# A change to a kernel

A Trainium2 kernel in Tile for eight cores. Each change is traced through the code before it is run; then its result is given, and at the end why.

## The inputs

From the reference program:

~~~python
kernel_name = 'mk_conv_preact_d1_conv_nchw64_f793cb'
~~~

The reference program's inputs, by name, type and shape, before any split over the cores:

~~~text
x: bfloat16 [8, 64, 224, 224]
L0_conv_W_id: bfloat16 [64, 64, 3, 3]
L0_conv_b_id: bfloat16 [64]
L0_conv_W_dl: bfloat16 [64, 64]
L0_conv_b_dl: bfloat16 [64]
L0_conv_W_al: bfloat16 [64, 64]
L0_conv_b_al: bfloat16 [64]
L0_conv_W1_low: bfloat16 [4, 64]
L0_conv_W2_low: bfloat16 [64, 4]
L0_conv_W_dh: bfloat16 [192, 192]
L0_conv_b_dh: bfloat16 [192]
L0_conv_W_ah: bfloat16 [192, 192]
L0_conv_b_ah: bfloat16 [192]
L0_conv_W1_high: bfloat16 [12, 192]
L0_conv_W2_high: bfloat16 [192, 12]
L0_conv_W_enc: bfloat16 [64, 256, 3, 3]
L0_conv_b_enc: bfloat16 [64]
~~~

## The kernel

This version passes the check below.

~~~python
import numpy as np
import ml_dtypes
import concourse.bass as bass
import concourse.tile as tile
from concourse import mybir
from concourse.libnrt import (
    PhysicalAddress,
    get_dma_mask_from_physical,
    logical_to_physical_core_id,
)
BF = mybir.dt.bfloat16
F32 = mybir.dt.float32
ALU = mybir.AluOpType
ACTF = mybir.ActivationFunctionType
AX = mybir.AxisListType
NC = 8
H = W = 224
C = 64
RS = H // NC
HALF = RS // 2
NK = HALF // 2
GN_N = 2 * H * W
EPS = 1e-5
DEC_LO = [-0.07576571478927333, -0.02963552764599851, 0.49761866763201545, 0.8037387518059161, 0.29785779560527736, -0.09921954357684722, -0.012603967262037833, 0.0322231006040427]
DEC_HI = [-0.0322231006040427, -0.012603967262037833, 0.09921954357684722, 0.29785779560527736, -0.8037387518059161, 0.49761866763201545, 0.02963552764599851, -0.07576571478927333]
MX = [0, 0, 6, 0, 0, 1, 1, 4, 5, 1, 3, 0, 0, 0, 3, 2]
MY = [0, 1, 0, 5, 2, 0, 2, 0, 0, 6, 0, 4, 6, 3, 5, 2]
def input_shard_spec():
    return {}
def _dilate(f, d):
    g = np.zeros((len(f) - 1) * d + 1)
    g[::d] = f
    return g
def _tables():
    base = np.convolve(_dilate(DEC_LO, 1), _dilate(DEC_LO, 2))
    gL = np.convolve(base, _dilate(DEC_LO, 4))
    gH = np.convolve(base, _dilate(DEC_HI, 4))
    n = H
    circ = {}
    for name, g in (("L", gL), ("H", gH)):
        m = np.zeros((n, n))
        for k, v in enumerate(g):
            m[np.arange(n), (np.arange(n) + k) % n] += v
        circ[name] = m
    def basis(u):
        b = np.cos(np.pi * u * (np.arange(n) + 0.5) / n) / np.sqrt(n)
        return b * np.sqrt(2.0) if u != 0 else b
    bs = np.stack([basis(u * 32) for u in range(7)], axis=1)
    proj = np.concatenate([circ["L"].T @ bs, circ["H"].T @ bs], axis=1)
    f = np.zeros((NC, 80, 2, 2, 74))
    for r in range(NC):
        for q in range(40):
            for par in range(2):
                rel = 2 * q + par if q < 39 else -2 + par
                for g in range(2):
                    dst = f[r, 40 * g + q, par, g]
                    for rho in range(30):
                        k = rel + 1 - rho
                        row = RS * r - 1 + rho
                        if 0 <= k < len(gL) and 0 <= row < H:
                            dst[2 * rho] = gL[k]
                            dst[2 * rho + 1] = gH[k]
                    if 0 <= rel < RS:
                        dst[60:74] = proj[RS * r + rel]
    ind = np.zeros((NC, 10, 4, W))
    for r in range(NC):
        for t, row in enumerate((RS * r, RS * r + 5, RS * r + 5, RS * r + RS - 1)):
            for dy in range(3):
                for dx in range(3):
                    for w in range(W):
                        ind[r, dy * 3 + dx, t, w] = 0 <= row + dy - 1 < H and 0 <= w + dx - 1 < W
            ind[r, 9, t, :] = 1
    hm = np.ones((NC, 128, 2))
    hm[0, :, 0] = 0
    hm[NC - 1, :, 1] = 0
    wf = np.zeros((112, 2, 462))
    for h in range(2):
        rows = slice(112 * h, 112 * h + 112)
        wf[:, h, 0:224] = circ["L"].T[rows]
        wf[:, h, 224:448] = circ["H"].T[rows]
        wf[:, h, 448:462] = proj[rows]
    psum = proj.sum(axis=0)
    d8 = (np.outer(psum, psum) / NC).reshape(2, 7, 2, 7).transpose(0, 2, 1, 3).reshape(196)
    dsum = np.array([bs[:, MX[g]].sum() * bs[:, MY[g]].sum() for g in range(16)])
    mask = np.zeros((49, 256))
    cf = np.zeros((128, 420))
    for o in range(256):
        g = o // 4 if o < 64 else (o - 64) // 12
        mask[MX[g] * 7 + MY[g], o] = 1
        if o < 64:
            cf[o, 384] = dsum[g]
        else:
            cf[(o - 64) % 96, 385 + (o - 64) // 96] = dsum[g]
    cf[:, 0:128] = np.kron(np.eye(64), np.ones((2, 2))) / GN_N
    for i in range(2):
        for c in range(64):
            for j in range(2):
                cf[i * 64 + c, 128 + 128 * i + j * 64 + c] = 1
    cf[:, 387] = 1.0
    gains = {"L": gL.sum(), "H": gH.sum()}
    for half, hh in enumerate("LH"):
        for kt, ww in enumerate("LH"):
            cf[64 * half : 64 * half + 64, 388 + kt] = -gains[hh] * gains[ww]
    for p in range(9):
        cf[p, 390 + p] = 1.0
    for p in range(128):
        cf[p, 400 + p % 2] = 1.0
        cf[p, 402 + p % 4] = 1.0
    cg = np.zeros((64, 452))
    cg[:, 0:196] = d8[None, :]
    cg[0:49, 196:452] = mask
    bf = ml_dtypes.bfloat16
    return dict(
        pf=f.reshape(NC, 80, 296).astype(bf),
        pi=ind.reshape(NC, 10, 896).astype(bf),
        hm=hm.astype(np.float32),
        wf=wf.reshape(112, 924).astype(bf),
        cf=cf.astype(np.float32),
        cg=cg.astype(np.float32),
        cb=np.eye(128).astype(bf),
    )
def kernel(tc, ins, outs):
    nc = tc.nc
    P = {k.replace("L0_conv_", ""): v for k, v in ins.items()}
    x = ins["x"]
    out = outs[0]
    T = _tables()
    dram = {k: nc.inline_tensor(v, name="tab_" + k) for k, v in T.items()}
    groups = [list(range(NC))]
    PE = nc.tensor
    V = nc.vector
    S = nc.scalar
    G = nc.gpsimd
    ET = mybir.EngineType
    from contextlib import ExitStack
    with ExitStack() as es:
        es.enter_context(tc.manual_schedule(engines={ET.PE, ET.Activation, ET.DVE, ET.SP, ET.Pool}))
        cp = es.enter_context(tc.sbuf_pool(name="cp", bufs=1))
        pA = es.enter_context(tc.psum_pool(name="pA", bufs=2))
        pB = es.enter_context(tc.psum_pool(name="pB", bufs=2))
        pC = es.enter_context(tc.psum_pool(name="pC", bufs=2))
        pid = nc.sync.partition_id()
        X = [cp.tile([128, 30, W], BF, name=f"X{p}") for p in range(4)]
        S1 = cp.tile([112, 2, 74, 64], BF, name="S1")
        bands = cp.tile([128, 30, 2, W], BF, name="bands")
        E = cp.tile([128, NK, 448], BF, name="E")
        cfT = cp.tile([128, 420], F32, name="cfT")
        cgT = cp.tile([64, 452], F32, name="cgT")
        cbT = cp.tile([128, 128], BF, name="cbT")
        pfT = cp.tile([128, 296], BF, name="pfT")
        indT = cp.tile([128, 4, W], BF, name="indT")
        hmT = cp.tile([128, 2], F32, name="hmT")
        wfT = cp.tile([112, 924], BF, name="wfT")
        junk = cp.tile([128, 10, W], BF, name="junk")
        x0s = ExitStack()
        x0p = x0s.enter_context(tc.sbuf_pool(name="x0p", bufs=1))
        x0 = x0p.tile([128, 32, 2, W], BF, name="x0")
        WidN = x0p.tile([64, 576], BF, name="WidN")
        WencN = x0p.tile([64, 2304], BF, name="WencN")
        WalN = cp.tile([64, 64], BF, name="WalN")
        WahN = x0p.tile([96, 2, 192], BF, name="WahN")
        WdlN = cp.tile([64, 64], BF, name="WdlN")
        WdhN = x0p.tile([96, 2, 192], BF, name="WdhN")
        W1lN = cp.tile([4, 64], BF, name="W1lN")
        W1hN = cp.tile([12, 192], BF, name="W1hN")
        W2lN = cp.tile([64, 4], BF, name="W2lN")
        W2hN = cp.tile([96, 2, 12], BF, name="W2hN")
        bvec = cp.tile([128, 8], BF, name="bvec")
        Bt = cp.tile([128, 64], BF, name="Bt")
        wz = cp.tile([128, 512], BF, name="wz")
        V.memset(wz[:], 0.0)
        splits = ((0, 9), (9, 15), (15, 24), (24, 32))
        G.dma_start(out=WidN[:], in_=P["W_id"][:, :, :, :].rearrange("o c a b -> o (c a b)"))
        G.dma_start(out=WencN[:], in_=P["W_enc"][:, :, :, :].rearrange("o c a b -> o (c a b)"))
        V.memset(pfT[64:128], 0.0)
        for i, (c0, c1) in enumerate(splits):
            (V if i < 2 else G).memset(x0[64:128, c0:c1].rearrange("p a b c -> p (a b c)").bitcast(F32), 0.0)
        V.memset(Bt[:], 0.0)
        V.memset(bvec[:], 0.0)
        V.memset(indT[:], 0.0)
        ident = cbT
        S.dma_start(out=cbT[:], in_=dram["cb"][:, :])
        pid_a = nc.scalar.partition_id()
        dummy = cp.tile([1, 1], F32, name="dummy")
        xv = x[:, :, :, :].rearrange("b c (r q two) w -> b r q c two w", r=NC, two=2)
        xr = x[:, :, :, :].rearrange("b c (r h) w -> b c r h w", r=NC)
        nb1 = (pid + 1) % NC
        nb7 = (pid + 7) % NC
        def load_rows(p, a, b):
            nc.sync.dma_start(
                out=X[p][:, 1 + a : 1 + b, :],
                in_=xr[2 * p : 2 * p + 2, :, bass.ds(pid, 1), a:b].rearrange("b c o h w -> (b c) (o h) w"),
            )
        def load_halo(p):
            nc.sync.dma_start(
                out=X[p][:, 0:1, :],
                in_=xr[2 * p : 2 * p + 2, :, bass.ds(nb7, 1), 27:28].rearrange("b c o h w -> (b c) (o h) w"),
            )
            nc.sync.dma_start(
                out=X[p][:, 29:30, :],
                in_=xr[2 * p : 2 * p + 2, :, bass.ds(nb1, 1), 0:1].rearrange("b c o h w -> (b c) (o h) w"),
            )
        def load_x0(blk, lo, n, q0, c0, c1, g, eng):
            eng.dma_start(
                out=x0[40 * g + lo : 40 * g + lo + n, c0:c1, :, :],
                in_=xv[0, bass.ds(blk, 1), q0 : q0 + n, 32 * g + c0 : 32 * g + c1].rearrange("o q c t w -> (o q) c t w"),
            )
        def load_x0s(c0, c1, g, eng=nc.sync, p=None):
            p = pid if p is None else p
            load_x0(p, 0, 14, 0, c0, c1, g, eng)
            load_x0((p + 1) % NC, 14, 14, 0, c0, c1, g, eng)
            load_x0((p + 2) % NC, 28, 11, 0, c0, c1, g, eng)
        load_x0s(0, 9, 0)
        load_x0s(0, 9, 1, S, pid_a)
        load_x0(nb7, 39, 1, 13, 0, 32, 0, nc.sync)
        load_x0((pid_a + 7) % NC, 39, 1, 13, 0, 32, 1, S)
        nc.sync.dma_start(out=pfT[0:80, :], in_=dram["pf"][bass.ds(pid, 1), :, :].rearrange("o p e -> (o p) e"))
        S.dma_start(out=WdlN[:], in_=P["W_dl"][:, :])
        S.dma_start(out=WdhN[:], in_=P["W_dh"][:, :].rearrange("(k p) c -> p k c", k=2))
        S.activation(dummy[:], wz[0:1, 0:1], ACTF.Sqrt)
        load_rows(0, 0, 14)
        for g in range(2):
            load_x0s(9, 15, g)
        load_rows(0, 14, 28)
        nc.sync.dma_start(out=cfT[:, 0:128], in_=dram["cf"][:, 0:128])
        for g in range(2):
            load_x0s(15, 24, g)
        for g in range(2):
            load_x0s(24, 32, g)
        nc.sync.dma_start(out=wfT[:], in_=dram["wf"][:, :])
        nc.sync.dma_start(out=cgT[:], in_=dram["cg"][:, :])
        nc.sync.dma_start(out=cfT[:, 128:420], in_=dram["cf"][:, 128:420])
        nc.sync.dma_start(out=hmT[:], in_=dram["hm"][bass.ds(pid, 1), :, :].rearrange("o p e -> (o p) e"))
        load_halo(0)
        nc.sync.dma_start(out=WalN[:], in_=P["W_al"][:, :])
        nc.sync.dma_start(out=WahN[:], in_=P["W_ah"][:, :].rearrange("(k p) c -> p k c", k=2))
        nc.sync.dma_start(out=indT[0:10], in_=dram["pi"][bass.ds(pid, 1), :, :].rearrange("o p (a b) -> (o p) a b", a=4))
        def load_pair(p):
            load_rows(p, 0, 14)
            load_rows(p, 14, 28)
            load_halo(p)
        G.dma_start(out=W1lN[:], in_=P["W1_low"][:, :])
        G.dma_start(out=W1hN[:], in_=P["W1_high"][:, :])
        G.dma_start(out=W2lN[:], in_=P["W2_low"][:, :])
        G.dma_start(out=W2hN[:], in_=P["W2_high"][:, :].rearrange("(k p) c -> p k c", k=2))
        col = lambda nm, a, b: P[nm][a:b].rearrange("(p one) -> p one", one=1)
        G.dma_start(out=bvec[0:64, 1:2], in_=col("b_dl", 0, 64))
        G.dma_start(out=bvec[0:96, 2:3], in_=col("b_dh", 0, 96))
        G.dma_start(out=bvec[0:96, 3:4], in_=col("b_dh", 96, 192))
        G.dma_start(out=bvec[0:64, 0:1], in_=col("b_id", 0, 64))
        G.dma_start(out=bvec[64:128, 0:1], in_=col("b_id", 0, 64))
        G.dma_start(out=bvec[0:64, 4:5], in_=col("b_al", 0, 64))
        G.dma_start(out=bvec[0:96, 5:6], in_=col("b_ah", 0, 96))
        G.dma_start(out=bvec[0:96, 6:7], in_=col("b_ah", 96, 192))
        G.dma_start(out=Bt[9:10, :], in_=P["b_enc"][:].rearrange("(one p) -> one p", one=1))
        Gm = cfT[:, 0:128]
        Rm = [cfT[:, 128:256], cfT[:, 256:384]]
        DCOL = cfT[0:96, 384:387]
        ONE = cfT[:, 387:388]
        NGAIN = cfT[:, 388:390]
        I9 = cfT[0:9, 390:399]
        SEL2 = cfT[:, 400:402]
        SEL4 = cfT[:, 402:406]
        D8 = cgT[:, 0:196]
        MASK = cgT[0:49, 196:452]
        def warm(n):
            for _ in range(n):
                ps = pC.tile([128, 512], F32, name="psWm", tag="c")
                PE.matmul(ps[:], wz[:, 0:128], wz[:], start=True, stop=True)
        W1T = cp.tile([96, 3, 12], BF, name="W1T")
        W2T = cp.tile([12, 3, 96], BF, name="W2T")
        WdT = cp.tile([64, 4, 192], BF, name="WdT")
        Wt = cp.tile([128, 9, 64], BF, name="Wt")
        WencT = x0p.tile([96, 3, 9, 64], BF, name="WencT")
        id2 = cp.tile([128, 64], BF, name="id2")
        bv = cp.tile([128, 8], F32, name="bv")
        bdD = cp.tile([96, 3], F32, name="bdD")
        V.memset(W1T[:], 0.0)
        V.memset(W2T[:], 0.0)
        V.memset(WencT[64:96, 0], 0.0)
        spl = ((0, 5), (5, 9))
        def bank(name, pool=pC, tag="c"):
            return pool.tile([128, 8, 64], F32, name=name, tag=tag)
        def id_transposes(s):
            t0, t1 = spl[s]
            ps = bank("psW")
            for t in range(t0, t1):
                for hh in range(2):
                    PE.matmul(ps[64 * hh : 64 * hh + 64, t - t0, :], WidN[:, t::9], ident[0:64, 0:64], start=True, stop=True)
            S.copy(Wt[:, t0:t1], ps[:, 0 : t1 - t0, :])
        def enc_transposes(blk, s, copy):
            k0, kn = ((0, 64), (64, 96), (160, 96))[blk]
            t0, t1 = spl[s]
            ps = bank("psE", pA, "a")
            for t in range(t0, t1):
                PE.matmul(ps[0:kn, t - t0, :], WencN[:, 9 * k0 + t : 9 * (k0 + kn) : 9], ident[0:64, 0:64], start=True, stop=True)
            return lambda: copy(WencT[0:kn, blk, t0:t1], ps[0:kn, 0 : t1 - t0, :])
        def wd_transposes():
            ps = pC.tile([128, 512], F32, name="psM", tag="c")
            PE.matmul(ps[0:64, 0:64], WdlN[:], ident[0:64, 0:64], start=True, stop=True)
            for k in range(2):
                PE.matmul(ps[0:64, 192 + 96 * k : 288 + 96 * k], WdhN[:, k, 0::3], ident[0:96, 0:96], start=True, stop=True)
            S.copy(WdT[:, 0, 0:64], ps[0:64, 0:64])
            S.copy(WdT[:, 1, :], ps[0:64, 192:384])
            ps = pC.tile([128, 512], F32, name="psM", tag="c")
            for b in range(1, 3):
                for k in range(2):
                    PE.matmul(ps[0:64, 192 * (b - 1) + 96 * k : 192 * (b - 1) + 96 * k + 96], WdhN[:, k, b::3], ident[0:96, 0:96], start=True, stop=True)
            S.copy(WdT[:, 2:4, :], ps[0:64, 0:384].rearrange("p (a b) -> p a b", a=2))
        def mlp_transposes():
            ps = pA.tile([128, 512], F32, name="psM", tag="a")
            PE.matmul(ps[0:64, 0:4], W1lN[:], ident[0:4, 0:4], start=True, stop=True)
            for k in range(2):
                PE.matmul(ps[0:96, 12 + 12 * k : 24 + 12 * k], W1hN[:, 96 * k : 96 * k + 96], ident[0:12, 0:12], start=True, stop=True)
            PE.matmul(ps[0:4, 64:128], W2lN[:], ident[0:64, 0:64], start=True, stop=True)
            for k in range(2):
                PE.matmul(ps[0:12, 128 + 96 * k : 224 + 96 * k], W2hN[:, k, :], ident[0:96, 0:96], start=True, stop=True)
            mlp_ps.append(ps)
        mlp_ps = []
        st = cp.tile([128, 4, 2], F32, name="st")
        sa = cp.tile([128, 4, 2], F32, name="sa")
        bn = cp.tile([128, 4, 14, 6], F32, name="bn")
        mv = cp.tile([128, 4, 3], F32, name="mv")
        def stat_v(p, q):
            V.bn_stats(bn[:, p, q], X[p][:, 1 + 2 * q : 3 + 2 * q, :].rearrange("p a b -> p (a b)"))
        def stat_a(p, na):
            src = X[p][:, 29 - na : 29, :]
            S.activation(junk[:, 0:na], src, ACTF.Square, accum_out=sa[:, p, 1:2])
            S.activation(junk[:, 0:na], src, ACTF.Identity, accum_out=sa[:, p, 0:1])
        def stat_end(p, na):
            nd = RS - na
            V.bn_aggr(mv[:, p, 0:2], bn[:, p, 0 : nd // 2])
            V.scalar_tensor_tensor(mv[:, p, 2:3], mv[:, p, 0:1], mv[:, p, 0:1], mv[:, p, 1:2], ALU.mult, ALU.add)
            if na:
                V.scalar_tensor_tensor(st[:, p, 0:1], mv[:, p, 0:1], float(nd * W), sa[:, p, 0:1], ALU.mult, ALU.add)
                V.scalar_tensor_tensor(st[:, p, 1:2], mv[:, p, 2:3], float(nd * W), sa[:, p, 1:2], ALU.mult, ALU.add)
            else:
                V.tensor_scalar(st[:, p, :], mv[:, p, 0:3:2], float(nd * W), None, ALU.mult)
        def allgather(dst, src):
            with tc.collective(replica_groups=groups, sems=1, shared_outs=[dst]) as cc:
                inc = cc.remote_dma_broadcast_einops(dst, src, remote_sem=cc.sems[0], repeat="R v e -> S (R v) e")
                cc.wait_inc(cc.sems[0], inc, acquire=[dst])
        def exchange(p0, n):
            nv = 2 * n
            ps = pC.tile([128, 512], F32, name="psX", tag="c")
            PE.matmul(ps[0:nv, 0:128], st[:, p0 : p0 + n, :].rearrange("p a b -> p (a b)"), Gm, start=True, stop=True)
            mine = cp.tile([nv, 128], F32, name=f"mine{p0}")
            V.tensor_copy(mine[:], ps[0:nv, 0:128])
            every = cp.tile([8 * nv, 128], F32, name=f"every{p0}")
            allgather(every[:], mine[:])
            return every
        mean = cp.tile([128, 5], F32, name="mean")
        rstd = cp.tile([128, 5], F32, name="rstd")
        sdv = cp.tile([128, 5], F32, name="sdv")
        shift = cp.tile([128, 5], F32, name="shift")
        cbias = cp.tile([128, 2, 4], F32, name="cbias")
        Wc = cp.tile([128, 4, 64], BF, name="Wc")
        edge = cp.tile([128, 4, 4], F32, name="edge")
        oneb = cp.tile([128, 1], BF, name="oneb")
        def affine(ps, cols, n, after=None):
            src = ps[:, 0 : 2 * n].rearrange("p (a b) -> p a b", b=2)
            sc = cp.tile([128, 2, n], F32, name=f"sc{cols.start}")
            dm = mean[:, cols]
            V.tensor_copy(dm, src[:, :, 0])
            V.tensor_tensor(sc[:, 0], dm, dm, ALU.mult)
            V.tensor_tensor(sc[:, 1], src[:, :, 1], sc[:, 0], ALU.subtract)
            V.tensor_scalar(sc[:, 1], sc[:, 1], 0.0, EPS, ALU.max, ALU.add)
            S.activation(sdv[:, cols], sc[:, 1], ACTF.Sqrt)
            if after:
                after()
            V.reciprocal(rstd[:, cols], sdv[:, cols])
            V.scalar_tensor_tensor(shift[:, cols], dm, -1.0, rstd[:, cols], ALU.mult, ALU.mult)
        def fold(p0, n):
            sl = slice(p0, p0 + n)
            ps2 = pC.tile([128, 512], F32, name="psR2", tag="c")
            for i in range(2):
                PE.matmul(ps2[:, 4 * i : 4 * i + n], Rm[i], mean[:, sl], start=True, stop=True)
            V.tensor_scalar(cbias[:, :, sl], ps2[:, 0:8].rearrange("p (a b) -> p a b", a=2)[:, :, 0:n], bv[:, 0:1], None, ALU.add)
        def fold_w(p0, n):
            for p in range(p0, p0 + n):
                V.scalar_tensor_tensor(Wc[:, p, :], id2[:], sdv[:, p : p + 1], Wt[:, 4, :], ALU.mult, ALU.add)
        def norm_halo(p, eng=V):
            for e in range(2):
                V.tensor_tensor(edge[:, p, 2 * e : 2 * e + 1], rstd[:, p : p + 1], hmT[:, e : e + 1], ALU.mult)
                V.tensor_tensor(edge[:, p, 2 * e + 1 : 2 * e + 2], shift[:, p : p + 1], hmT[:, e : e + 1], ALU.mult)
                row = 29 * e
                eng.tensor_scalar(X[p][:, row, :], X[p][:, row, :], edge[:, p, 2 * e : 2 * e + 1], edge[:, p, 2 * e + 1 : 2 * e + 2], ALU.mult, ALU.add)
        def norm(p, a, b, eng=V):
            eng.tensor_scalar(X[p][:, a:b, :], X[p][:, a:b, :], rstd[:, p : p + 1], shift[:, p : p + 1], ALU.mult, ALU.add)
        fv = pfT[:].rearrange("p (a b) -> p a b", a=2)
        S1e = [S1[:, h].rearrange("p k (g c) -> p c g k", g=2) for h in range(2)]
        ev = [0]
        def step1(c0, n, who=(V, S)):
            for h in range(2):
                ps = pB.tile([128, 512], F32, name="ps1", tag=f"b{ev[0] % 2}")
                for ci in range(n):
                    for par in range(2):
                        PE.matmul(
                            ps[0:112, 148 * ci : 148 * ci + 148],
                            x0[:, c0 + ci, par, 112 * h : 112 * h + 112],
                            fv[:, par, :],
                            start=par == 0,
                            stop=par == 1,
                        )
                eng = S.copy if who[h] is S else V.tensor_copy
                eng(S1e[h][:, c0 : c0 + n], ps[0:112, 0 : 148 * n].rearrange("p (c g k) -> p c g k", g=2, k=74))
                ev[0] += 1
        bsh = cp.tile([128, 2, 3], F32, name="bsh")
        scl = cp.tile([128, 3], F32, name="scl")
        def step2(rho, who=(S, S), tag="c"):
            ps = (pC if tag == "c" else pB).tile([128, 512], F32, name="ps2", tag=tag)
            for h in range(2):
                PE.matmul(ps[:, 0:448], S1[:, h, 2 * rho : 2 * rho + 2, :].rearrange("p a b -> p (a b)"), wfT[:, 462 * h : 462 * h + 448], start=h == 0, stop=h == 1)
            e = 1 if rho == 0 else 2 if rho == 29 else 0
            for kt in range(2):
                src = ps[:, 224 * kt : 224 * kt + 224]
                if who[kt] is not S:
                    who[kt].tensor_scalar(bands[:, rho, kt, :], src, scl[:, e : e + 1], bsh[:, kt, e : e + 1], ALU.mult, ALU.add)
                else:
                    S.activation(bands[:, rho, kt, :], src, ACTF.Identity, bias=bsh[:, kt, e : e + 1], scale=scl[:, e : e + 1])
        rng = {0: (slice(1, 224), slice(0, 223)), 1: (slice(0, 224), slice(0, 224)), 2: (slice(0, 223), slice(1, 224))}
        taps = [4, 1, 7, 0, 3, 6, 2, 5, 8]
        Weff = cp.tile([128, 2, 9, 64], BF, name="Weff")
        lk = cp.tile([128, 448], F32, name="lk")
        etaps = [1, 0, 2, 4, 3, 5, 7, 6, 8]
        def enc(k, mid=None):
            ps = pA.tile([128, 2, W], F32, name="psEn", tag="a")
            for n, (kt, t) in enumerate([(kt, t) for kt in range(2) for t in etaps]):
                if n == 9 and mid:
                    mid()
                dy, dx = divmod(t, 3)
                oc, ic = rng[dx]
                for j in range(2):
                    r0 = 14 * j + 2 * k + dy
                    PE.matmul(ps[64 * j : 64 * j + 64, :, oc], Weff[:, kt, t, :], bands[:, r0 : r0 + 2, kt, ic], start=n == 0, stop=False)
            for j in range(2):
                t0 = 0 if (j == 0 and k == 0) else 2 if (j == 1 and k == NK - 1) else 1
                PE.matmul(ps[64 * j : 64 * j + 64], Bt[:], indT[:, t0 : t0 + 2, :], start=False, stop=True)
            pf = ps[:].rearrange("p a b -> p (a b)")
            S.activation(lk[:], pf, ACTF.Copy, scale=0.01)
            V.tensor_tensor(E[:, k, :], pf, lk[:], ALU.max)
        def conv(k, p, pt=None, n0=0, n1=9):
            if pt is None:
                pt = [pB.tile([128, 512], F32, name=f"pt{i}", tag=f"b{i}") for i in range(2)]
            for n, t in list(enumerate(taps))[n0:n1]:
                dy, dx = divmod(t, 3)
                oc, ic = rng[dx]
                for j in range(2):
                    for i in range(2):
                        r0 = 14 * j + 2 * k + dy
                        hs = slice(64 * i, 64 * i + 64)
                        w = Wc[hs, p, :] if t == 4 else Wt[hs, t, :]
                        PE.matmul(
                            pt[i][64 * j : 64 * j + 64, 0:448].rearrange("p (a b) -> p a b", a=2)[:, :, oc],
                            w,
                            X[p][hs, r0 : r0 + 2, ic],
                            start=n == 0,
                            stop=n == 8,
                        )
            return pt
        def evict(k, p, pt, stage, s0, step):
            for i in range(2):
                V.scalar_tensor_tensor(stage[:, s0 + step * i, :], pt[i][:, 0:448], cbias[:, i, p : p + 1], E[:, k, :], ALU.add, ALU.add)
        NA = 4
        NP = (RS - NA) // 2
        warm(10)
        id_transposes(0)
        id_transposes(1)
        warm(3)
        step1(0, 3)
        step1(3, 3)
        step1(6, 3)
        mlp_transposes()
        V.tensor_copy(W1T[0:64, 0, 0:4], mlp_ps[0][0:64, 0:4])
        V.tensor_copy(W1T[:, 1:3, :], mlp_ps[0][0:96, 12:36].rearrange("p (a b) -> p a b", a=2))
        V.tensor_copy(W2T[0:4, 0, 0:64], mlp_ps[0][0:4, 64:128])
        V.tensor_copy(W2T[:, 1:3, :], mlp_ps[0][0:12, 128:320].rearrange("p (a b) -> p a b", a=2))
        wd_transposes()
        for blk in range(2):
            for h in range(2):
                enc_transposes(blk, h, S.copy)()
                warm(1)
        for q in range(7):
            stat_v(0, q)
        step1(9, 3, (S, S))
        step1(12, 3, (S, S))
        stat_a(0, NA)
        for q in range(7, NP):
            stat_v(0, q)
        stat_end(0, NA)
        enc_transposes(2, 0, S.copy)()
        enc_transposes(2, 1, S.copy)()
        warm(5)
        step1(15, 3, (S, S))
        ev0 = exchange(0, 1)
        V.memset(X[1][0:1, 1, 0:2], 0.0)
        load_pair(1)
        step1(18, 3, (S, V))
        step1(21, 3, (S, V))
        V.tensor_copy(bv[:], bvec[:])
        V.tensor_copy(oneb[:], ONE)
        V.tensor_tensor(bdD[:], bv[0:96, 1:4], DCOL, ALU.mult)
        V.tensor_copy(id2[0:64, :], ident[0:64, 0:64])
        V.tensor_copy(id2[64:128, :], ident[64:128, 64:128])
        step1(24, 3, (S, V))
        psd = pC.tile([128, 512], F32, name="psd", tag="c")
        PE.matmul(psd[:, 0:2], ev0[:], SEL2[0:16, :], start=True, stop=True)
        PE.matmul(psd[0:64, 2:4], ev0[:, 0:64], SEL2[0:16, :], start=True, stop=True)
        PE.matmul(psd[64:128, 2:4], ev0[:, 0:64], SEL2[0:16, :], start=True, stop=True)
        src = psd[:, 0:4].rearrange("p (a b) -> p a b", b=2)
        sc = cp.tile([128, 2, 2], F32, name="sc0")
        c5 = slice(0, 5, 4)
        V.tensor_copy(mean[:, c5], src[:, :, 0])
        V.tensor_tensor(sc[:, 0], mean[:, c5], mean[:, c5], ALU.mult)
        V.tensor_tensor(sc[:, 1], src[:, :, 1], sc[:, 0], ALU.subtract)
        V.tensor_scalar(sc[:, 1], sc[:, 1], 0.0, EPS, ALU.max, ALU.add)
        S.activation(sdv[:, c5], sc[:, 1], ACTF.Sqrt)
        step1(27, 3, (S, S))
        step1(30, 2, (S, S))
        m0, a0 = mean[:, 4:5], rstd[:, 4:5]
        V.reciprocal(rstd[:, c5], sdv[:, c5])
        WdS = cp.tile([64, 4, 192], BF, name="WdS")
        nm0 = cp.tile([64, 1], F32, name="nm0")
        V.tensor_scalar(nm0[:], mean[0:64, 4:5], -1.0, None, ALU.mult)
        V.tensor_copy(scl[:, 0:1], a0)
        V.scalar_tensor_tensor(shift[:, 0:1], mean[:, 0:1], -1.0, rstd[:, 0:1], ALU.mult, ALU.mult)
        V.tensor_scalar(WdS[:, 0, 0:64], WdT[:, 0, 0:64], rstd[0:64, 4:5], None, ALU.mult)
        V.tensor_scalar(WdS[:, 1:4, :], WdT[:, 1:4, :], rstd[0:64, 4:5], None, ALU.mult)
        for e in range(2):
            V.tensor_tensor(scl[:, 1 + e : 2 + e], a0, hmT[:, e : e + 1], ALU.mult)
        for kt in range(2):
            V.tensor_scalar(bsh[:, kt, :], scl[:], m0, NGAIN[:, kt : kt + 1], ALU.mult, ALU.mult)
        S.activation(dummy[:], wz[0:1, 0:1], ACTF.Sigmoid)
        norm_halo(0, G)
        norm(0, 1, 4, G)
        norm(0, 14, 18, G)
        psz = pC.tile([128, 512], F32, name="psz", tag="c")
        psz4 = psz[0:64, 0:196].rearrange("p (h a u v) -> p h a u v", h=2, a=2, u=7)
        for hu in range(2):
            for u in range(7):
                for h in range(2):
                    PE.matmul(
                        psz4[:, hu, :, u, :],
                        S1[:, h, 60 + 7 * hu + u, :],
                        wfT[:, 462 * h + 448 : 462 * h + 462],
                        start=h == 0,
                        stop=h == 1,
                    )
        zg = cp.tile([64, 4, 49], BF, name="zg")
        V.scalar_tensor_tensor(zg[:].rearrange("p a b -> p (a b)"), D8, nm0[:], psz[0:64, 0:196], ALU.mult, ALU.add)
        fold_w(0, 1)
        step2(0)
        psp = pA.tile([128, 512], F32, name="psp", tag="a")
        PE.matmul(psp[0:49, 0:64], zg[:, 0, :], WdS[:, 0, 0:64], start=True, stop=True)
        for b in range(3):
            PE.matmul(psp[0:49, 64:256], zg[:, 1 + b, :], WdS[:, 1 + b, :], start=b == 0, stop=b == 2)
        pm = x0p.tile([49, 256], BF, name="pm")
        V.tensor_tensor(pm[:], psp[0:49, 0:256], MASK, ALU.mult)
        step2(1)
        psy = pA.tile([128, 512], F32, name="psy", tag="a")
        PE.matmul(psy[0:1, 0:256], oneb[0:49, :], pm[:], start=True, stop=True)
        ymine = x0p.tile([1, 256], BF, name="ymine")
        V.tensor_copy(ymine[:], psy[0:1, 0:256])
        yall = cp.tile([8, 256], BF, name="yall")
        allgather(yall[:], ymine[:])
        step2(2, (V, V))
        fold(0, 1)
        pt00 = conv(0, 0, None, 0, 1)
        stat_v(1, 0)
        psq = pA.tile([128, 512], F32, name="psq", tag="a")
        for k, o0 in enumerate((0, 64, 160)):
            PE.matmul(psq[0:96, k : k + 1], yall[:, o0 : o0 + 96], oneb[0:8, :], start=True, stop=True)
        yv = cp.tile([96, 3], BF, name="yv")
        V.tensor_tensor(yv[:], psq[0:96, 0:3], bdD[:], ALU.add)
        V.memset(X[2][0:1, 1, 0:2], 0.0)
        load_pair(2)
        load_pair(3)
        conv(0, 0, pt00, 1, 2)
        psh = pA.tile([128, 512], F32, name="psh", tag="a")
        PE.matmul(psh[0:12, 0:1], W1T[:, 0, :], yv[:, 0:1], start=True, stop=True)
        for k in range(2):
            PE.matmul(psh[0:12, 1:2], W1T[:, 1 + k, :], yv[:, 1 + k : 2 + k], start=k == 0, stop=k == 1)
        hid = cp.tile([12, 2], BF, name="hid")
        V.tensor_scalar(hid[:], psh[0:12, 0:2], 0.0, None, ALU.max)
        conv(0, 0, pt00, 2, 3)
        pss = pA.tile([128, 512], F32, name="pss", tag="a")
        PE.matmul(pss[0:96, 0:1], W2T[:, 0, :], hid[:, 0:1], start=True, stop=True)
        for k in range(2):
            PE.matmul(pss[0:96, 1 + k : 2 + k], W2T[:, 1 + k, :], hid[:, 1:2], start=True, stop=True)
        sg = cp.tile([96, 3], F32, name="sg")
        S.activation(sg[:], pss[0:96, 0:3], ACTF.Sigmoid)
        sWl = x0p.tile([64, 64], BF, name="sWl")
        S.activation(sWl[:], WalN[:], ACTF.Copy, scale=sg[0:64, 0:1])
        step2(3)
        sWh = x0p.tile([96, 2, 192], BF, name="sWh")
        sba = x0p.tile([96, 3, 9], BF, name="sba")
        for k in range(2):
            V.tensor_scalar(sWh[:, k], WahN[:, k], sg[:, 1 + k : 2 + k], None, ALU.mult)
        step2(14, (S, S))
        for kt in range(2):
            for s, (t0, t1) in enumerate(spl):
                ps = bank("psF", (pA, pB)[kt], f"b{s}" if kt else "a")
                if kt == 0:
                    PE.matmul(ps[0:64, 0 : t1 - t0, :], sWl[:], WencT[0:64, 0, t0:t1, :], start=True, stop=True)
                    hb = ((64, 1),)
                else:
                    hb = ((0, 0), (64, 2))
                for p0, b in hb:
                    for k in range(2):
                        PE.matmul(ps[p0 : p0 + 64, 0 : t1 - t0, :], sWh[:, k, b::3], WencT[:, 1 + k, t0:t1, :], start=k == 0, stop=k == 1)
                (S.copy if s == 1 else V.tensor_copy)(Weff[:, kt, t0:t1], ps[:, 0 : t1 - t0, :])
        step2(15, (S, S))
        step2(16, (V, V))
        for blk in range(3):
            S.activation(sba[:, blk], bv[0:96, 4 + blk : 5 + blk].to_broadcast([96, 9]), ACTF.Copy, scale=sg[:, blk : blk + 1])
        step2(17, (S, S))
        for a, b in ((4, 7), (18, 22), (7, 10), (22, 25), (10, 14), (25, 29)):
            norm(0, a, b, G)
        conv(0, 0, pt00, 3, 9)
        b9 = x0p.tile([9, 9, 64], F32, name="b9")
        def bias_row():
            for s, (t0, t1) in enumerate(spl):
                ps9 = pC.tile([128, 8, 64], F32, name="ps9", tag="c")
                for blk in range(3):
                    PE.matmul(ps9[0:9, 0 : t1 - t0, :], sba[:, blk, :], WencT[:, blk, t0:t1, :], start=blk == 0, stop=blk == 2)
                V.tensor_tensor(b9[:, t0:t1], ps9[0:9, 0 : t1 - t0, :], I9[:, t0:t1].rearrange("p (a one) -> p a one", one=1).to_broadcast([9, t1 - t0, 64]), ALU.mult)
            with nc.allow_low_precision("bias row"):
                V.tensor_reduce(Bt[0:9, :], b9[:].rearrange("p t o -> p o t"), AX.X, ALU.add)
        pools = {}
        ov = out[:, :, :, :].rearrange("b o (r j k) w -> r j o b (k w)", r=NC, j=2)
        nship = [0]
        def ship(b0, nb, k0, nk, stage):
            land = pools["lnd"].tile([128, 7, 4, 448], BF, name="land")
            if nb * nk == 2:
                parts = [[1, 2, 3, 4, 5], [6, 7]]
            else:
                parts = [[1], [2, 4], [3, 5], [6, 7]]
            part_of = {r: g for g, rs in enumerate(parts) for r in rs}
            with tc.collective(
                replica_groups=groups,
                sems=len(parts),
                shared_outs=[land[:]],
                alternate_barrier_sems=True,
                stream=f"ship{nship[0] % 2}",
            ) as cc:
                nship[0] += 1
                for arm in tc.SwitchCoreId([ET.Pool, ET.SP], n=128):
                    lg = arm.logical
                    r = lg % NC
                    if r == 0:
                        cc.wait_entry_barrier(synchronizes=[land[:]])
                        for j in range(2):
                            hs = slice(64 * j, 64 * j + 64)
                            nc.sync.dma_start(
                                out=ov[0, j, :, b0 : b0 + nb, 448 * k0 : 448 * (k0 + nk)],
                                in_=stage[hs, 0 : nb * nk].rearrange("p (b s) e -> p b (s e)", b=nb),
                            )
                        for g, rs in enumerate(parts):
                            inc = sum(
                                get_dma_mask_from_physical(
                                    logical_to_physical_core_id(q, 0), logical_to_physical_core_id(0, 0)
                                ).bit_count()
                                for q in rs
                            )
                            cc.wait_inc(cc.sems[g], inc, acquire=[land[:, q - 1] for q in rs])
                            if nb * nk == 2:
                                for j in range(2):
                                    for b in range(nb):
                                        nc.sync.dma_start(
                                            out=ov[rs[0] : rs[-1] + 1, j, :, b0 + b, 448 * k0 : 448 * (k0 + nk)].rearrange("r o e -> o r e"),
                                            in_=land[64 * j : 64 * j + 64, rs[0] - 1 : rs[-1], b],
                                        )
                            else:
                                for rr in rs:
                                    for j in range(2):
                                        nc.sync.dma_start(
                                            out=ov[rr, j, :, b0 : b0 + nb, 448 * k0 : 448 * (k0 + nk)],
                                            in_=land[64 * j : 64 * j + 64, rr - 1].rearrange("p (b s) e -> p b (s e)", b=nb),
                                        )
                    else:
                        tgt = PhysicalAddress.from_phys(logical_to_physical_core_id(lg - r, arm.node_id_4), node_id=arm.node_id_4)
                        mask = get_dma_mask_from_physical(arm.pa.phys, tgt.phys)
                        cc.remote_dma(
                            land[:, r - 1, 0 : nb * nk].rearrange("p a e -> p (a e)"),
                            stage[:, 0 : nb * nk].rearrange("p a e -> p (a e)"),
                            remote_sem=cc.sems[part_of[r]],
                            pid=tgt.pnc,
                            routing_id=tgt.rid,
                            dma_engine_mask=mask,
                        )
        def new_stage():
            return pools["stg"].tile([128, 4, 448], BF, name="stage")
        fills = []
        def fill(n):
            for _ in range(min(n, len(fills))):
                fills.pop(0)()
        def rows_of(k):
            return [r for r in (2 * k + 2, 2 * k + 3, 2 * k + 16, 2 * k + 17) if r < 14 or r > 17] if 0 < k < NK else []
        NB = 10
        def add_stats(p):
            for q in range((RS - NB) // 2):
                fills.append(lambda q=q: stat_v(p, q))
            fills.append(lambda: stat_end(p, NB))
        def add_norm(p):
            fills.append(lambda: norm_halo(p))
            for a in range(1, 29, 7):
                fills.append(lambda a=a: norm(p, a, a + 7))
        evs = {}
        def take(p0, n):
            psr = pC.tile([128, 512], F32, name="psr", tag="c")
            sel = SEL2[0:16, :] if n == 1 else SEL4[0:32, :]
            PE.matmul(psr[:, 0 : 2 * n], evs[p0][:], sel, start=True, stop=True)
            affine(psr, slice(p0, p0 + n), n)
            fold_w(p0, n)
        def put(p0, n):
            evs[p0] = exchange(p0, n)
        def unit(k, p, stage, s0, step, n1=4, n2=4, pt=None):
            pt = pt or conv(k, p)
            fill(n1)
            evict(k, p, pt, stage, s0, step)
            fill(n2)
        dummy_sqrt = lambda: S.activation(dummy[:], wz[0:1, 0:1], ACTF.Sqrt)
        def mid0():
            bias_row()
            stat_a(1, NB)
            for q in range(1, (RS - NB) // 2):
                stat_v(1, q)
            stat_end(1, NB)
        def woven(k, p, rows, who=(S, S)):
            pt = conv(k, p, None, 0, 2)
            for i, rho in enumerate(rows):
                step2(rho, who)
                conv(k, p, pt, 2 + 2 * i, min(9, 4 + 2 * i))
            conv(k, p, pt, 2 + 2 * len(rows), 9)
            return pt
        enc(0, mid0)
        x0s.close()
        pools["stg"] = es.enter_context(tc.sbuf_pool(name="stg", bufs=3))
        pools["lnd"] = es.enter_context(tc.sbuf_pool(name="lnd", bufs=2))
        stageA = new_stage()
        put(1, 1)
        dummy_sqrt()
        evict(0, 0, pt00, stageA, 0, 1)
        ship(0, 2, 0, 1, stageA)
        fill(99)
        add_stats(2)
        pt = woven(1, 0, (4, 5, 18, 19))
        fill(3)
        take(1, 1)
        norm_halo(1)
        for a in (1, 15):
            norm(1, a, a + 14)
        enc(1)
        stat_a(2, NB)
        fold(1, 1)
        stageB = new_stage()
        evict(1, 0, pt, stageB, 0, 1)
        ship(0, 2, 1, 1, stageB)
        stageC = new_stage()
        unit(0, 1, stageC, 0, 2, 0, 2)
        unit(1, 1, stageC, 1, 2, 0, 99)
        ship(2, 2, 0, 2, stageC)
        add_stats(3)
        def inner(k, n, mid=None, late=None):
            rows = rows_of(k)
            pt = woven(k, 0, rows)
            if mid:
                mid()
            fill(n)
            enc(k)
            if late:
                late()
            stage = new_stage()
            evict(k, 0, pt, stage, 0, 1)
            unit(k, 1, stage, 2, 1, n // 2, n)
            ship(0, 4, k, 1, stage)
        def outer(p, k):
            stage = new_stage()
            unit(k, p, stage, 0, 2, 2, 2)
            unit(k + 1, p, stage, 1, 2, 2, 2)
            ship(2 * p, 2, k, 2, stage)
        inner(2, 4, lambda: put(2, 1), lambda: stat_a(3, NB))
        def mid3():
            fill(99)
            take(2, 1)
            add_norm(2)
            fill(99)
            put(3, 1)
        inner(3, 0, mid3, lambda: fold(2, 1))
        outer(2, 0)
        outer(2, 2)
        take(3, 1)
        add_norm(3)
        inner(4, 0, lambda: fill(99), lambda: fold(3, 1))
        outer(3, 0)
        outer(3, 2)
        inner(5, 0)
        outer(2, 4)
        inner(6, 0)
        outer(3, 4)
        stage = new_stage()
        unit(6, 2, stage, 0, 1)
        unit(6, 3, stage, 2, 1)
        ship(4, 4, 6, 1, stage)
~~~

## The check

Each version is built for the chip and then run in the instruction-level simulator with its race detector on. The run must end, and the outputs must be finite and agree with the reference within bounds. A version can fail by a data race, a semaphore race, a deadlock, NaN or inf, wrong values, a read of memory that it has not written, or a refusal by the build. The simulator fills memory that was never written with NaN and refuses most reads of bytes that still belong to an earlier tile. Tile gives a tile its slot at its first write; tiles of one tag take their slots in the order in which the code first writes them, while other ready work may be reordered; a deadlock over slots is found when the kernel is built.

## Change 1, to the kernel above

~~~diff
--- before.py
+++ after.py
@@ -147,14 +147,14 @@
         cfT = cp.tile([128, 420], F32, name="cfT")
         cgT = cp.tile([64, 452], F32, name="cgT")
         cbT = cp.tile([128, 128], BF, name="cbT")
-        pfT = cp.tile([128, 296], BF, name="pfT")
+        pfT = cp.tile([80, 296], BF, name="pfT")
         indT = cp.tile([128, 4, W], BF, name="indT")
         hmT = cp.tile([128, 2], F32, name="hmT")
         wfT = cp.tile([112, 924], BF, name="wfT")
         junk = cp.tile([128, 10, W], BF, name="junk")
         x0s = ExitStack()
         x0p = x0s.enter_context(tc.sbuf_pool(name="x0p", bufs=1))
-        x0 = x0p.tile([128, 32, 2, W], BF, name="x0")
+        x0 = x0p.tile([80, 32, 2, W], BF, name="x0")
         WidN = x0p.tile([64, 576], BF, name="WidN")
         WencN = x0p.tile([64, 2304], BF, name="WencN")
         WalN = cp.tile([64, 64], BF, name="WalN")
@@ -169,12 +169,10 @@
         Bt = cp.tile([128, 64], BF, name="Bt")
         wz = cp.tile([128, 512], BF, name="wz")
         V.memset(wz[:], 0.0)
-        splits = ((0, 9), (9, 15), (15, 24), (24, 32))
         G.dma_start(out=WidN[:], in_=P["W_id"][:, :, :, :].rearrange("o c a b -> o (c a b)"))
         G.dma_start(out=WencN[:], in_=P["W_enc"][:, :, :, :].rearrange("o c a b -> o (c a b)"))
-        V.memset(pfT[64:128], 0.0)
-        for i, (c0, c1) in enumerate(splits):
-            (V if i < 2 else G).memset(x0[64:128, c0:c1].rearrange("p a b c -> p (a b c)").bitcast(F32), 0.0)
+        G.dma_start(out=WdlN[:], in_=P["W_dl"][:, :])
+        G.dma_start(out=WdhN[:], in_=P["W_dh"][:, :].rearrange("(k p) c -> p k c", k=2))
         V.memset(Bt[:], 0.0)
         V.memset(bvec[:], 0.0)
         V.memset(indT[:], 0.0)
@@ -215,8 +213,6 @@
         load_x0(nb7, 39, 1, 13, 0, 32, 0, nc.sync)
         load_x0((pid_a + 7) % NC, 39, 1, 13, 0, 32, 1, S)
         nc.sync.dma_start(out=pfT[0:80, :], in_=dram["pf"][bass.ds(pid, 1), :, :].rearrange("o p e -> (o p) e"))
-        S.dma_start(out=WdlN[:], in_=P["W_dl"][:, :])
-        S.dma_start(out=WdhN[:], in_=P["W_dh"][:, :].rearrange("(k p) c -> p k c", k=2))
         S.activation(dummy[:], wz[0:1, 0:1], ACTF.Sqrt)
         load_rows(0, 0, 14)
         for g in range(2):
@@ -463,46 +459,50 @@
                 V.scalar_tensor_tensor(stage[:, s0 + step * i, :], pt[i][:, 0:448], cbias[:, i, p : p + 1], E[:, k, :], ALU.add, ALU.add)
         NA = 4
         NP = (RS - NA) // 2
-        warm(10)
-        id_transposes(0)
-        id_transposes(1)
-        warm(3)
+        warm(12)
         step1(0, 3)
+        warm(1)
         step1(3, 3)
+        warm(1)
         step1(6, 3)
+        warm(1)
         mlp_transposes()
         V.tensor_copy(W1T[0:64, 0, 0:4], mlp_ps[0][0:64, 0:4])
         V.tensor_copy(W1T[:, 1:3, :], mlp_ps[0][0:96, 12:36].rearrange("p (a b) -> p a b", a=2))
         V.tensor_copy(W2T[0:4, 0, 0:64], mlp_ps[0][0:4, 64:128])
         V.tensor_copy(W2T[:, 1:3, :], mlp_ps[0][0:12, 128:320].rearrange("p (a b) -> p a b", a=2))
-        wd_transposes()
-        for blk in range(2):
-            for h in range(2):
-                enc_transposes(blk, h, S.copy)()
-                warm(1)
+        id_transposes(0)
+        id_transposes(1)
+        enc_transposes(0, 0, S.copy)()
+        enc_transposes(0, 1, S.copy)()
+        warm(3)
         for q in range(7):
             stat_v(0, q)
         step1(9, 3, (S, S))
+        warm(1)
         step1(12, 3, (S, S))
-        stat_a(0, NA)
         for q in range(7, NP):
             stat_v(0, q)
         stat_end(0, NA)
-        enc_transposes(2, 0, S.copy)()
-        enc_transposes(2, 1, S.copy)()
-        warm(5)
+        wd_transposes()
+        enc_transposes(1, 0, S.copy)()
+        stat_a(0, NA)
+        warm(8)
         step1(15, 3, (S, S))
         ev0 = exchange(0, 1)
         V.memset(X[1][0:1, 1, 0:2], 0.0)
         load_pair(1)
         step1(18, 3, (S, V))
+        enc_transposes(1, 1, V.tensor_copy)()
         step1(21, 3, (S, V))
         V.tensor_copy(bv[:], bvec[:])
         V.tensor_copy(oneb[:], ONE)
         V.tensor_tensor(bdD[:], bv[0:96, 1:4], DCOL, ALU.mult)
         V.tensor_copy(id2[0:64, :], ident[0:64, 0:64])
         V.tensor_copy(id2[64:128, :], ident[64:128, 64:128])
+        warm(1)
         step1(24, 3, (S, V))
+        enc_transposes(2, 0, S.copy)()
         psd = pC.tile([128, 512], F32, name="psd", tag="c")
         PE.matmul(psd[:, 0:2], ev0[:], SEL2[0:16, :], start=True, stop=True)
         PE.matmul(psd[0:64, 2:4], ev0[:, 0:64], SEL2[0:16, :], start=True, stop=True)
@@ -517,6 +517,7 @@
         S.activation(sdv[:, c5], sc[:, 1], ACTF.Sqrt)
         step1(27, 3, (S, S))
         step1(30, 2, (S, S))
+        enc_transposes(2, 1, S.copy)()
         m0, a0 = mean[:, 4:5], rstd[:, 4:5]
         V.reciprocal(rstd[:, c5], sdv[:, c5])
         WdS = cp.tile([64, 4, 192], BF, name="WdS")
~~~

### Trace

1. The diff, hunk by hunk.
 - Tiles: `pfT` goes from 128 to 80 partitions, and so does `x0`.
 - Setup: `splits`, the memset of `pfT[64:128]` and the four memsets of `x0[64:128]` go. The loads of `WdlN` and `WdhN` move from the S queue to the G queue, ahead of the memsets of `Bt`, `bvec` and `indT`.
 - Loads: the two S-queue loads of those weights go.
 - Main sequence: `warm` counts change (tag "c"). `id_transposes` (tag "c") moves behind `step1(6, 3)` and `mlp_transposes`. `wd_transposes` (tag "c") and the blocks of `enc_transposes` (tag "a") spread over later places. `stat_a(0, NA)`, which writes `junk` and `sa`, moves from before the second `stat_v` loop to after `stat_end(0, NA)`.
 - Tail: `enc_transposes(2, 0, ...)` follows `step1(24, 3, ...)`, and `enc_transposes(2, 1, ...)` follows `step1(30, 2, ...)`.

2. Is every row of the 80-partition `x0` written before `step1` reads it? `load_x0` writes `x0[40 * g + lo : 40 * g + lo + n, ...]`. For g=0: lo 0, n 14 gives rows 0..13; lo 14 gives 14..27; lo 28, n 11 gives 28..38; the `nb7` load with lo 39, n 1 gives row 39. For g=1 the same lands on 40..79. Columns 0..9, 9..15, 15..24 and 24..32 cover 32, and the row-39 and row-79 loads take `0, 32`. All 80 rows are covered for all columns.

3. Do the operands of the `step1` matmuls agree? The stationary operand is `x0[:, c0 + ci, par, 112*h : 112*h + 112]`, now [80, 112]; the moving one is `fv[:, par, :]`, where `fv = pfT[:].rearrange("p (a b) -> p a b", a=2)`, now [80, 2, 148]. Both contract over 80 partitions starting at 0. Output is `ps[0:112, 148*ci : ...]`, at most 444 fp32, inside one bank. The table `pf` has 80 rows, and `pfT[0:80, :]` is filled whole. The removed memsets only zeroed rows 80..127, which contributed zero, plus 64..79, which the loads overwrote. The sums are therefore unchanged.

4. Do other readers need the dropped partitions? `x0` is read only in `step1`, and `pfT` only through `fv`. `splits` is named nowhere after the removed loop. An SBUF tile of fewer partitions takes the same bytes per partition, so no space moves.

5. Are the G-queue loads of `WdlN` and `WdhN` legal? They are plain DMAs with the same dtype on both sides, so they can be issued from GpSimd. Their reader `wd_transposes` now runs later, after the moved loads, under the same names. The tiles are created a few lines above the new DMAs. That is closed by `WdlN = cp.tile(...)` standing before `V.memset(wz[:], 0.0)`.

6. Are the moved weight transposes still ahead of their readers? `Wt` is written by `id_transposes(0)` and `(1)` before `fold_w(0, 1)` and `conv(0, 0, None, 0, 1)`. `WdT` is written by `wd_transposes` before `V.tensor_scalar(WdS[:, 0, 0:64], WdT[:, 0, 0:64], ...)`. `WencT` blocks 0, 1 and 2 are all complete after `step1(30, 2)`, and their first reader is the `psF` loop, far later. `enc_transposes(1, 1, V.tensor_copy)` copies PSUM [96, 4, 64] to bf16 SBUF, which VectorE may do.

7. Does the PSUM ring still turn? Tag "a" has two slots. `mlp_transposes` takes one, read by the four V copies straight after. Each `enc_transposes` takes one and is emptied at once by the lambda's call. Tag "c" is taken by `warm`, `id_transposes`, `wd_transposes`, `psX` and `psd` in code order, each with its reader directly after it, or none for `warm`. Nothing holds a slot over a later allocation that must feed it.

8. Now `stat_a`, which moved. The passing code has `stat_a(0, NA)`, then the `stat_v` loop, then `stat_end(0, NA)`. The new code reads:
 `for q in range(7, NP): stat_v(0, q)`
 `stat_end(0, NA)`
 `wd_transposes()`
 `enc_transposes(1, 0, S.copy)()`
 `stat_a(0, NA)`
 With NA = 4, NP = 12 and nd = 24, `bn_aggr` takes `bn[:, 0, 0:12]`, all written by `stat_v` for q 0..11.

9. Does `stat_end(0, 4)` need anything from `stat_a`? `if na:` holds, so it issues `V.scalar_tensor_tensor(st[:, p, 0:1], mv[:, p, 0:1], float(nd * W), sa[:, p, 0:1], ALU.mult, ALU.add)` and the same for `sa[:, p, 1:2]`. So it reads `sa[:, 0, 0:1]` and `sa[:, 0, 1:2]`.

10. Who writes `sa` before that? The tile is made by `sa = cp.tile([128, 4, 2], F32, name="sa")` with no memset. Its only writers are the two `accum_out=sa[:, p, ...]` lines in `stat_a`. The first call in program order is the moved one; the others are `stat_a(1, NB)` in `mid0`, and those for 2 and 3 later. No writer of any byte of `sa` precedes this read.

11. Could the dependency tracker put `stat_a` first regardless? Dependencies are taken from the traced order: the read comes first, so the later ScalarE write is a write-after-read that must wait for the read. The engine orders are also given by the `manual_schedule` over all five engines. The ordering therefore runs against the data, and the read finds bytes that no instruction has written. In addition, a tile gets its slot at its first write, and `sa` has none yet at that point.

12. What follows if the read is let through? The bytes are NaN, so `st[:, 0, 0:2]` is NaN. It goes into `exchange(0, 1)`, then `mean`, and every output would be spoiled. The read itself comes before all of that.

13. Remaining places. `exchange(0, 1)` reads only `st` for pair 0, so it does not wait for the moved `stat_a`. The `junk` buffer is only scratch. `X[0]` rows 25..28, which `stat_a` reads, are still raw there, since `norm(0, ...)` on G comes later and depends on these reads. No race arises.

14. Weighing. The narrowed tiles, the moved DMAs and the reshuffled transposes close. The one fault is that `stat_end(0, NA)` consumes `sa[:, 0, :]` before `stat_a(0, NA)` has produced it, on every schedule. The forecast is a read of memory that was never written, met either as the tile is read without a prior write or in the simulator; NaN in `st` would be the consequence of that same read.

Verdict before the run: it reads memory that it has not written, or goes out of bounds (chance of passing: 3 in 100).

### Result

The version read memory that it had not written, or went out of bounds.

~~~text
concourse.bass_interp.WorkerFailure: Worker process crashed during simulation: 1 (exit code 1), 2 (exit code 1), 3 (exit code 1), 4 (exit code 1), 5 (exit code 1), 6 (exit code 1), 7 (exit code 1), 8 (exit code 1)
Worker 1 raised RuntimeError: Attempt to read data for sbuf tensor sa_219 (id: 45) accessed memory that's uninitialized
(The other workers' errors are in this exception's `raised`, and on stderr.)
~~~

## Trying a fix

Steps 9 to 11 found this fault: the uninitialized read of `sa_219` is the one by `stat_end(0, NA)` ahead of `stat_a(0, NA)`. The repair must put `stat_end(0, NA)` behind that call; moving the reader keeps the change's late `stat_a`.

~~~diff
--- before.py
+++ after.py
@@ -484,8 +484,8 @@
         for q in range(7, NP):
             stat_v(0, q)
-        stat_end(0, NA)
         wd_transposes()
         enc_transposes(1, 0, S.copy)()
         stat_a(0, NA)
+        stat_end(0, NA)
         warm(8)
         step1(15, 3, (S, S))
~~~

Both `accum_out` writes of `sa[:, 0, :]` now precede their reader, and `exchange(0, 1)` still follows it, so `st` is complete. VectorE has no work between the old and new places that ScalarE's copies need, so no cycle arises. No bytes or semaphores are added. What remains is a fault that the early read hid, in the 80-partition tiles or the moved transposes; both look closed in the code. Chance of passing: 92 in 100.

The patched version passed the check.

The run confirms that the patched version passes whole; it was not run on a chip. The patch cures the fault: the two reads of `sa` now follow their writers. VectorE's own order stays as it was, since only TensorE and ScalarE have instructions between the old and the new place of `stat_end(0, NA)`. No run tested the narrowed tiles or the moved transposes alone.

## Why change 1 failed

The rule that decides the case is that memory never written may as a rule not be read, and it comes from the check's text. Dependencies follow the traced order, so a writer that stands later in the code cannot serve an earlier read. Before the change, `stat_a(0, NA)` stood ahead of the second `stat_v` loop and so ahead of `stat_end(0, NA)`. A chip would be harmed too (not run): by the code, `st` would be formed from leftover bytes in place of the sums over rows 25 to 28.

The trace in hindsight. The forecast was right, by the true cause. Steps 9 and 10 decided it. Step 7 holds: each `id_transposes` ends in its own copy, and the first instruction after the three matmuls into `psd` is `V.tensor_copy(mean[:, c5], src[:, :, 0])`, which reads it through `src`. The result confirms the read and leaves the NaN path of step 12 not run. The patched version passed, which bears out steps 2 to 7 in the simulator, for the version as a whole.

To carry over. When a change reorders calls that produce and consume a tile, list the writers of each tile that the consumer reads and check that every byte it reads is written before it in code order, above all where the tile has no memset.
